# A change to a kernel

A Trainium2 kernel in Tile. Each change is traced through the code before it is run; then its result is given, and at the end why.

## The kernel

This version passes the check below. Parts that the changes do not touch are left out, as marked.

~~~python
from contextlib import ExitStack, nullcontext
import concourse.bass as bass
import concourse.tile as tile
from concourse import bass_isa, mybir
from concourse.masks import make_identity
from concourse._compat import with_exitstack
F32 = mybir.dt.float32
F8 = mybir.dt.float8e4
AF = mybir.ActivationFunctionType
ALU = mybir.AluOpType
AX = mybir.AxisListType
P = 128
HEADS = 4
HD = P // HEADS
RS = 16
STEP = RS - 2
NR = (P - RS) // STEP + 1
NT = RS * RS
RB = 4
LB = 8
NBLK = P // RB
NU2 = NBLK // 2
QW = P + 2
LN_EPS = 1e-5
BN_EPS = 1e-5
ROUND = 12582912.0
N_TAPS = 25
MAX_SCORE = 64.0
GR = 16
CW = P // 2
KD = 2 * (GR + 4)
NCK = 8
MANUAL = {mybir.EngineType.PE, mybir.EngineType.Activation, mybir.EngineType.DVE, mybir.EngineType.SP}
def row_chunks(start, stop, n=RB):
    return [(r, min(n, stop - r)) for r in range(start, stop, n)]
@with_exitstack
def layers(
# ... lines 38 to 63 left out
):
    nc = tc.nc
    B = x.shape[0]
    PSUM = bass.MemoryType.PSUM
    tag = "s" if safe else "f"
    const = ctx.enter_context(tc.tile_pool(name=f"const_{tag}", bufs=1))
    dram = ctx.enter_context(
        tc.tile_pool(name=f"dram_{tag}", bufs=1, space=bass.MemoryType.DRAM)
    )
    xf_d = [dram.tile([P, P * P], F32, name=f"xf_d{b}") for b in range(B)]
    y2_d = [dram.tile([P + 4, 2, 2 * P, CW], F32, name=f"y2_d{b}") for b in range(B)]
    cv_d = [dram.tile([P // GR, 2 * P, GR * P], F32, name=f"cv_d{b}") for b in range(B)]
    dw_d = dram.tile([2 * NCK, KD, 3, 16 * 32], F32, name="dw_d")
    pad_d = dram.tile([2 * GR + 3, 7, 2 * P], F32, name="pad_d")
    band_d = dram.tile([32, 3, KD, 2 * P], F32, name="band_d")
    c1_d = [dram.tile([P, P * P], F32, name=f"c1_d{b}") for b in range(B - 1)]
    id_d = [dram.tile([P, P * P], F32, name=f"id_d{b}") for b in range(B)]
    vectors, used = const.tile([P, 24], F32, name="vectors"), [0]
    def vector(v, name):
        n = v.shape[0] // P
        t = vectors[:, used[0] : used[0] + n]
        used[0] += n
        nc.sync.dma_start(out=t, in_=v.rearrange("(h p) -> p h", p=P))
        return t
    nc.scalar.preload_act_table_set("natural_log_exp_and_others")
    ident = const.tile([P, P], F32, name="ident")
    make_identity(nc, ident)
    ones = const.tile([P, HD], F32, name="ones")
    nc.vector.memset(ones, 1.0)
    eps_t = const.tile([P, 1], F32, name="eps_t")
    nc.vector.memset(eps_t, LN_EPS)
    mhalf = const.tile([P, 2], F32, name="mhalf")
    nc.vector.memset(mhalf, -0.5)
    wqkv = const.tile([P, 3 * P], F32, name="wqkv")
    nc.sync.dma_start(out=wqkv, in_=w_qkv)
    g1, b1 = vector(ln1_g, "g1"), vector(ln1_b, "b1")
    wo = const.tile([P, P], F32, name="wo")
# ... lines 101 to 103 left out
    wp0 = const.tile([P, 2, P], F32, name="wp0")
    nc.sync.dma_start(out=wp0, in_=w_p0.rearrange("p (h m) -> p h m", h=2))
    bp0 = vector(b_p0, "bp0")
    with (
        tc.tile_pool(name=f"prep_{tag}", bufs=1) as prep,
        tc.tile_pool(name=f"ps_p_{tag}", bufs=1, space=PSUM) as ps_p,
    ):
        center = prep.tile([P, P], F32, name="center")
        nc.vector.tensor_scalar(center, ident, -1.0 / P, None, ALU.add)
        nc.vector.tensor_scalar(wqkv[:, :P], wqkv[:, :P], float(HD) ** -0.5, None, ALU.mult)
        pb = ps_p.tile([P, 8], F32, name="pb")
        qb = const.tile([P, 1], F32, name="qb")
        nc.tensor.matmul(pb[:, 0:1], wqkv[:, :P], b1, start=True, stop=True)
        nc.vector.tensor_copy(qb, pb[:, 0:1])
        bv = prep.tile([P, 1], F32, name="bv")
# ... lines 119 to 127 left out
        for w in (wqkv, wp0.rearrange("p h m -> p (h m)")):
            n = w.shape[1]
            pw = ps_p.tile([P, 3 * P], F32, name="pw")
            nc.tensor.matmul(pw[:, :n], center, w, start=True, stop=True)
            nc.vector.tensor_copy(w, pw[:, :n])
    quad = const.tile([P, HEADS], F32, name="quad")
    nc.vector.tensor_reduce(quad, ident.rearrange("p (q d) -> p q d", d=32), AX.X, ALU.add)
    bands = [(b, i) for b in range(B) for i in range(NR)]
    units = [(b, g, 4) for b in range(B - 1) for g in (0, 4)] + [(B - 1, g, n) for g, n in ((0, 4), (4, 2), (6, 2))]
    sctx = ctx.enter_context(ExitStack())
    stp = sctx.enter_context(tc.tile_pool(name=f"st0_{tag}", bufs=1))
    st0 = stp.tile([P, NCK, 2, 4, len(units), 6], F32, name="st0")
    mvp = stp.tile([P, 2, NCK * 2 * 4], F32, name="mvp")
    def chunk_stats(k):
        flat = st0[:, k].rearrange("p a j n s -> p (a j) (n s)")
        for m in range(8):
            nc.vector.bn_aggr(mvp[:, :, 8 * k + m], flat[:, m, :])
    with ExitStack() as actx:
        pool = lambda name, bufs, **k: actx.enter_context(
            tc.tile_pool(name=f"{name}_{tag}", bufs=bufs, **k)
        )
        rp, op = pool("rp", 2), pool("op", 2)
        y2p = pool("y2p", 1)
        work, dev, xnp, xfp = pool("work", 1), pool("dev", 2), pool("xnp", 3), pool("xfp", 2)
        rowp = pool("rowp", 4, space=bass.MemoryType.DRAM)
        small = pool("small", 6)
        ps_s, ps_o, ps_m = (pool(n, k, space=PSUM) for n, k in (("ps_s", 1), ("ps_o", 1), ("ps_m", 3)))
        bctx = actx.enter_context(ExitStack())
        pool = lambda name, bufs: bctx.enter_context(tc.tile_pool(name=f"{name}_{tag}", bufs=bufs))
        xp, yp, sums = pool("xp", 2), pool("yp", 2), pool("sums", 1)
        up, wp, cp = pool("up", 3), pool("wp", 2), pool("cp", 3)
        att, attn_t, attn_v = pool("att", 2 if safe else 4), pool("attn_t", 2), pool("attn_v", 2)
        y2t = [[y2p.tile([P, RB, 2, CW], F32, name=f"y2_{h}{n}") for n in range(2)] for h in range(2)]
        stores = []
        xb, xr, yr, qs, kr, ob = {}, {}, {}, {}, {}, {}
        def scratch(n):
            return up.tile([P, 32 * CW], F32, name="u")[:, :n]
        def band_matrices():
            held = {}
            def zeros():
                zero = scratch(2 * 2 * 2 * CW)
                nc.gpsimd.memset(zero, 0.0)
                held["taps"] = taps = scratch(2 * P)[:N_TAPS]
                nc.sync.dma_start(out=taps, in_=dw_k.rearrange("c o i j -> (o i j) c"))
                n = (2 * GR + 3) * 7 * 2 * P // P
                nc.sync.dma_start(
                    out=pad_d.rearrange("y x c -> (y x c)").rearrange("(p n) -> p n", p=P),
                    in_=zero[:, :n],
                )
                held["zero"] = zero
            def edges(b):
                for d in (y2_d[b][0:2], y2_d[b][P + 2 :]):
                    nc.sync.dma_start(
                        out=d.rearrange("r e c x -> (r e c x)").rearrange("(p n) -> p n", p=P),
                        in_=held["zero"],
                    )
            def padded_taps():
                for dy in range(5):
                    nc.sync.dma_start(
                        out=pad_d[GR - 1 + dy, 1:6, :], in_=held["taps"][5 * dy : 5 * dy + 5, :]
                    )
            def by_outputs(ro):
                for eo in range(2):
                    nc.sync.dma_start(
                        out=band_d[2 * ro + eo].rearrange("s (r e) c -> s r (e c)", e=2),
                        in_=bass.AP(
                            pad_d.tensor,
                            pad_d[GR - 1 - ro, 1 - eo, 0:1].offset,
                            [[4 * P, 3], [7 * 2 * P, GR + 4], [1, 4 * P]],
                        ),
                    )
            def load(c, s):
                by_m = scratch(32 * 64)[:KD].rearrange("p (m c) -> p m c", m=32)
                nc.sync.dma_start(
                    out=by_m, in_=band_d[:, s, :, c : c + 64].rearrange("m p c -> p m c")
                )
                held[c, s] = by_m
# ... lines 205 to 218 left out
            def several(*steps):
                def run_all():
                    for s in steps:
                        s()
                return run_all
            each = lambda f, args: [lambda a=a: f(*a) for a in args]
            pieces = [(c, s) for c in range(0, 2 * P, 64) for s in range(3)]
            steps = [zeros, *each(edges, [(b,) for b in range(B)]), padded_taps, lambda: None]
            steps += each(by_outputs, [(ro,) for ro in range(GR)])
            steps += [lambda: None, lambda: load(*pieces[0])]
            for n, p in enumerate(pieces):
                steps.append(
                    several(lambda p=p: turn(*p, 0), *each(load, pieces[n + 1 : n + 2]))
                )
                steps.append(lambda p=p: turn(*p, 1))
            return steps
        def quantised(n, w):
            q = const.tile([P, 9, P], F8, name=f"wq{n}")
            ks = const.tile([P, 1], F32, name=f"kscale{n}")
            wq.append(q)
            kscale.append(ks)
            held = {}
            def load():
                held["w"] = scratch(9 * P)
                nc.sync.dma_start(out=held["w"], in_=w)
            def largest():
                am = small.tile([P, 1], F32, name="am", bufs=2)
                nc.vector.tensor_reduce(am, held["w"], AX.X, ALU.max, apply_absolute_value=True)
                held["row"] = row = rowp.tile([4, 256], F32, name="row")
                store(row[0:1, :P].rearrange("a p -> p a"), am)
            def spread():
                row = held["row"]
                held["am"] = dev.tile([P, 256], F32, name="rstd")[:, :P]
                nc.sync.dma_start(out=held["am"], in_=bass.AP(row.tensor, row.offset, [[0, P], [1, P]]))
            def scales():
                alpha = held["alpha"] = small.tile([P, 1], F32, name="alpha", bufs=2)
                nc.vector.tensor_reduce(alpha, held["am"], AX.X, ALU.max)
                nc.vector.tensor_scalar(alpha, alpha, 1e-12, None, ALU.add)
                nc.vector.tensor_scalar(ks, alpha, 1.0 / 105.0, None, ALU.mult)
                held["ra"] = small.tile([P, 1], F32, name="ra", bufs=2)
                nc.vector.reciprocal(held["ra"], alpha)
            def clip():
                nc.vector.tensor_scalar(held["w"], held["w"], held["ra"], 1.0, ALU.mult, ALU.min)
            def widen():
                nc.vector.tensor_scalar(held["w"], held["w"], -1.0, 7.0, ALU.max, ALU.mult)
            def to_int():
                nc.vector.tensor_scalar(held["w"], held["w"], ROUND, None, ALU.add)
            def to_f8():
                nc.vector.tensor_scalar(
                    q.rearrange("p t o -> p (t o)"), held["w"], ROUND, None, ALU.subtract, saturate=False
                )
            def clip_all():
                scales()
                clip()
            return [load, largest, spread, clip_all, widen, to_int, to_f8]
        def selector(room):
            sel = room[:, : 4 * P].rearrange("p (q m) -> p q m", m=P)
            firsts = ident[:, 0:P:32]
            nc.vector.tensor_copy(
                sel, bass.AP(firsts.tensor, firsts.offset, [firsts.ap[0], firsts.ap[1], [0, P]])
            )
            return sel
        def normalise(src, n, sel=None):
            held = {}
            w = n // 4
            def squares():
                held["sq"] = sq = work.tile([P, LB * P], F32, name="sq")
                nc.scalar.activation(sq[:, :n], src(), AF.Square)
            def variance():
                ps = ps_m.tile([P, 2, 256], F32, name="pm")
                for m, v in enumerate((src(), held.pop("sq"))):
                    for q in range(4):
                        nc.tensor.matmul(
# ... lines 292 to 294 left out
                held["rstd"] = rstd = dev.tile([P, 256], F32, name="rstd")
# ... lines 296 to 301 left out
            def deviation():
                rstd = held.pop("rstd")[:, :w]
                nc.scalar.activation(rstd, rstd, AF.Ln, bias=eps_t)
                nc.scalar.activation(rstd, rstd, AF.Exp, scale=-0.5)
                if sel is not None:
                    held["rstd"] = rstd
                    return
                held["row"] = row = rowp.tile([4, 256], F32, name="row")
                nc.scalar.dma_start(out=row[:, :w], in_=rstd[0:P:32, :])
            def spread():
                if sel is not None:
                    rstd = held.pop("rstd")
                    held["all"] = [ps_m.tile([P, 2, n // 4], F32, name="pm") for _ in range(2)]
# ... lines 315 to 318 left out
                    held["xn"] = xnp.tile([P, LB * P], F32, name="xn")
                    return
                row = held.pop("row")
                held["xn"] = xn = xnp.tile([P, LB * P], F32, name="xn")
# ... lines 323 to 326 left out
            def scaled():
                xn = held.pop("xn")
                halves = [xn[:, hh * n // 2 : (hh + 1) * n // 2] for hh in range(2)]
                for hh, t in enumerate(halves):
                    by = held["all"][hh].rearrange("p q w -> p (q w)") if sel is not None else t
                    nc.vector.tensor_tensor(t, by, src()[:, hh * n // 2 : (hh + 1) * n // 2], ALU.mult)
                return halves
            return squares, variance, deviation, spread, scaled
        def store(out, in_):
            stores.append((out, in_))
        def flush(n, engine=nc.sync):
            for out, in_ in stores[:n]:
                engine.dma_start(out=out, in_=in_)
            del stores[:n]
        def product(out, w, v):
            for q in range(4):
                m = slice(32 * q, 32 * q + 32)
                nc.tensor.matmul(out[m], w[:, m], v, start=True, stop=True)
        def rows_of(t, r, n):
            return t[:, r : r + n, :].rearrange("p r c -> p (r c)")
        def windows(a, n):
            a = a[:, : n * P]
            return bass.AP(a.tensor, a.offset, [a.ap[0], [STEP, NR], [P, n], [1, RS]])
        def load_rows(pool, name, t, r, n):
            b, i = bands[t]
            xt = pool.tile([P, LB * P], F32, name=name)
            nc.sync.dma_start(
                out=xt[:, : n * P].rearrange("p (r c) -> p r c", c=P),
                in_=x[b, :, i * STEP + r : i * STEP + r + n, :],
            )
            return xt
        def row_blocks(t):
            return row_chunks(0 if bands[t][1] == 0 else 2, RS, LB)
        def load_ahead(t, n):
            if t + 1 < len(bands):
                nxt = row_blocks(t + 1)[n]
                xb[t + 1, nxt[0]] = load_rows(xp, "xt", t + 1, *nxt)
        def ln1_begin(t):
            b, i = bands[t]
            qs[t] = yp.tile([P, RS, P], F32, name="q")
            if i:
                nc.gpsimd.tensor_copy(rows_of(qs[t], 0, 2), rows_of(qs[t - 1], RS - 2, 2))
            for held, name in ((yr, "yr"), (kr, "kr")):
                held[t] = yp.tile([P, NR, RS, RS], F32, name=name)
                if i:
                    nc.gpsimd.tensor_copy(
                        held[t][:, :, 0:2, :], held[t - 1][:, :, RS - 2 :, :]
                    )
        def ln1_chunks(t, sel=None):
            chunks = []
            for at, (r, n) in enumerate(row_blocks(t)):
# ... lines 378 to 381 left out
                def second(r=r, n=n, at=at, held=held, scaled=scaled):
                    held["xn"] = scaled()
                    load_ahead(t, at)
                    for hh in range(2):
                        nc.gpsimd.tensor_copy(
                            yr[t][:, :, r + hh * n // 2 : r + (hh + 1) * n // 2, :],
                            windows(held["xn"][hh], n // 2),
                        )
                def project(m, hh, r=r, n=n // 2, held=held):
                    r = r + hh * n
                    pm = ps_m.tile([P, 512], F32, name="pm")
                    product(pm[:, : n * P], wqkv[:, m * P : (m + 1) * P], held["xn"][hh])
                    if m:
                        nc.scalar.copy(kr[t][:, :, r : r + n, :], windows(pm, n))
                    else:
                        nc.scalar.activation(
                            rows_of(qs[t], r, n), pm[:, : n * P], AF.Identity, bias=qb
                        )
                chunks.append(
                    [squares, variance, deviation, spread, second]
                    + [lambda p=project, m=m, hh=hh: p(m, hh) for hh in range(2) for m in range(2)]
                )
            return chunks
        def post_begin(t):
            b, i = bands[t]
            rows = RS if i == NR - 1 else STEP
            o = ob[t]
            if i:
                nc.gpsimd.tensor_tensor(o[:, 0:2, :], o[:, 0:2, :], ob[t - 1][:, RS - 2 :, :], ALU.add)
                nc.gpsimd.tensor_scalar(o[:, 0:2, :], o[:, 0:2, :], 0.5, 1.0, ALU.mult, ALU.mult)
            seam = o[:, :rows, STEP : STEP * NR].rearrange("p r (j c) -> p r j c", c=STEP)[:, :, :, 0:2]
            nc.gpsimd.tensor_scalar(seam, seam, 0.5, 1.0, ALU.mult, ALU.mult)
        def finished(t):
            return row_chunks(0, RS if bands[t][1] == NR - 1 else STEP, LB)
        def fetch(t, n):
            xr[t, n] = load_rows(rp, "xr", t, *finished(t)[n])
        def post_chunks(t, sel=None):
            b, i = bands[t]
            chunks = []
            for at, (r, n) in enumerate(finished(t)):
                held = {}
                squares, variance, deviation, spread, scaled = normalise(
                    lambda n=n, held=held: held["xf"][:, : n * P], n * P, sel
                )
                def project(hh, r=r, n=n, at=at, held=held):
                    if hh == 0:
                        held["xf"] = xfp.tile([P, LB * P], F32, name="xf")
                    px = slice(hh * n // 2 * P, (hh + 1) * n // 2 * P)
                    pm = ps_m.tile([P, 512], F32, name="pm")
                    po = pm[:, : n // 2 * P]
                    product(po, wo, rows_of(ob[t], r + hh * n // 2, n // 2))
                    nc.vector.scalar_tensor_tensor(
                        held["xf"][:, px], po, bo, xr[t, at][:, px], ALU.add, ALU.add
                    )
                    if hh:
                        store(
                            xf_d[b][:, (i * STEP + r) * P : (i * STEP + r + n) * P],
                            held["xf"][:, : n * P],
                        )
                def second(held=held, scaled=scaled):
                    held["xn"] = scaled()
                def p0(h, hh, r=r, n=n // 2, held=held):
                    row = i * STEP + r + hh * n
                    pm = ps_m.tile([P, 512], F32, name="pm")
                    product(pm[:, : n * P], wp0[:, h, :], held["xn"][hh])
                    y = y2t[h].pop(0)
                    y2t[h].append(y)
                    nc.scalar.activation(
                        y[:, :n],
                        pm[:, : n * P].rearrange("p (r c e) -> p r e c", r=n, e=2),
                        AF.Identity, bias=bp0[:, h : h + 1],
                    )
                    store(
                        y2_d[b][row + 2 : row + n + 2, :, h * P : (h + 1) * P, :].rearrange(
                            "r e p x -> p (r e) x"
                        ),
                        y[:, :n].rearrange("p r e x -> p (r e) x"),
                    )
                chunks.append(
                    [lambda p=project: p(0), lambda p=project: p(1), squares, variance, deviation, spread, second]
                    + [lambda p=p0, h=h, hh=hh: p(h, hh) for hh in range(2) for h in range(2)]
                )
            return chunks
        def weights(wt, k, jj, n, dma):
            for half in range(2):
                dma(
                    out=wt[64 * half : 64 * half + KD].rearrange("p s c m -> p s (c m)"),
                    in_=dw_d[2 * k + half, :, :, 256 * jj : 256 * (jj + n)],
                )
        def depthwise(outs, wt, ut, n):
            for j in range(n // 4):
                for s, (a, z) in ((1, (0, CW)), (0, (1, CW)), (2, (0, CW - 1))):
                    for half in range(2):
                        hs = slice(64 * half, 64 * half + KD)
                        for q in range(4):
                            c = 4 * j + q
                            nc.tensor.matmul(
                                outs[half][32 * q : 32 * q + 32, j, :, a:z],
                                wt[hs, s, c, :], ut[hs, :, c, a + s - 1 : z + s - 1],
                                start=(s == 1), stop=(s == 2),
                            )
        def input_of(b, g, ng, ch, n, a, z):
            return bass.AP(
                y2_d[b].tensor,
                y2_d[b][GR * g + a, 0, ch, 0:1].offset,
                [[2 * P * CW, 2 * (z - a)], [GR * 2 * 2 * P * CW, ng], [1, n * CW]],
            )
        def conv_steps(n, ahead=2):
            b, g0, ng = units[n]
            nc_ = min(8, 32 // ng)
            tiles = [(k, jj, c) for k in range(NCK) for jj in range(2) for c in range(0, 8, nc_)]
            steps, U, W = [], {}, {}
            nj = nc_ // 4
            def load_weights(at):
                if at == len(tiles):
                    return
                k, jj, c = tiles[at]
                if c == 0:
                    W[k, jj] = wp.tile([P, 3, 8, 32], F32, name="w")
                    weights(W[k, jj], k, jj, 1, nc.sync.dma_start)
            def load(at):
                k, jj, c = tiles[at]
                ut = up.tile([P, 32 * CW], F32, name="u")[:, : ng * nc_ * CW]
                U[at] = ut = ut.rearrange("p (g c x) -> p g c x", g=ng, c=nc_)
                for half in range(2):
                    ch = 32 * k + 16 * half + 8 * jj + c
                    for a, z in ((0, GR), (GR, GR + 4)):
                        nc.sync.dma_start(
                            out=ut[64 * half + 2 * a : 64 * half + 2 * z].rearrange(
                                "p g c x -> p g (c x)"
                            ),
                            in_=input_of(b, g0, ng, ch, nc_, a, z),
                        )
            def products(at):
                k, jj, c0 = tiles[at]
                ut, wt = U.pop(at), W[k, jj]
                pc = [ps_m.tile([P, nj, ng, CW], F32, name="pm") for _ in range(2)]
                depthwise(pc, wt[:, :, c0:], ut, nc_)
                for half in range(2):
                    cv = cp.tile([P, nj, ng, CW], F32, name="c")
                    nc.scalar.copy(
                        cv.rearrange("p j g x -> p (j g x)"), pc[half].rearrange("p j g x -> p (j g x)")
                    )
                    for j in range(nj):
                        nc.vector.bn_stats(
                            st0[:, k, half, 2 * jj + c0 // 4 + j, n, :], cv[:, j].rearrange("p g x -> p (g x)")
                        )
                        ch = 32 * k + 16 * half + 8 * jj + c0 + 4 * j
                        store(
                            bass.AP(
                                cv_d[b].tensor,
                                cv_d[b][g0, ch, 0:1].offset,
                                [[CW, P], [2 * P * GR * P, ng], [1, CW]],
                            ),
                            cv[:, j],
                        )
            def begin():
                load_weights(0)
                for at in range(ahead):
                    load(at)
            steps.append(begin)
            for at in range(len(tiles)):
                def one(at=at):
                    load_weights(at + 1)
                    if at + ahead < len(tiles):
                        load(at + ahead)
                    products(at)
                steps.append(one)
            return steps
        def conv_rest(n, w_t, u_t, c_t):
            b, g0, ng = units[n]
            early = 3
            at = GR + 2
            def load(k, a, z, g, m):
                for half in range(2):
                    ch = 32 * k + 16 * half
                    nc.sync.dma_start(
                        out=U[k][64 * half + 2 * a : 64 * half + 2 * z, g : g + m].rearrange(
                            "p g c x -> p g (c x)"
                        ),
                        in_=input_of(b, g0 + g, m, ch, 16, a, z),
                    )
            U = [u_t.tile([P, ng, 16, CW], F32, name=f"u{k}") for k in range(NCK)]
            W = [w_t.tile([P, 3, 16, 32], F32, name=f"w{k}") for k in range(NCK)]
            for k in range(NCK):
                weights(W[k], k, 0, 2, nc.gpsimd.dma_start)
            for k in range(early):
                load(k, 0, at, 0, 1)
            def late(k):
                if k < early:
                    load(k, 0, at, 1, 1)
                    load(k, at, GR + 4, 0, ng)
                else:
                    load(k, 0, GR, 0, ng)
                    load(k, GR, GR + 4, 0, ng)
            def step(k):
                sc = ps_s.tile([P, 2, 2, NT], F32, name=f"sc{k % 2}")
# ... lines 579 to 583 left out
                for half in range(2):
                    cv = c_t.tile([P, 4, ng, CW], F32, name="c", bufs=3)
# ... lines 586 to 593 left out
                    for g in range(ng):
                        engine.dma_start(
                            out=bass.AP(
                                cv_d[b].tensor,
                                cv_d[b][g0 + g, 32 * k + 16 * half, 0:1].offset,
                                [[CW, P], [4 * GR * P, 4], [1, CW]],
                            ),
                            in_=cv[:, :, g],
                        )
            def run_all():
                for k in range(4):
                    late(k)
                for k in range(NCK):
                    step(k)
                    chunk_stats(k)
                    if k + 4 < NCK:
                        late(k + 4)
            return run_all
        def attention(t):
            b, i = bands[t]
            S = {}
            def begin():
                ob[t] = op.tile([P, RS, P], F32, name="ob")
            def queries(j, hs, r=0, n=RS):
                return qs[t][hs, r : r + n, j * STEP : j * STEP + RS]
            def region(src, j):
                return src[t][:, j].rearrange("p r c -> p (r c)")
            def values_in(j):
                two = range(j, min(j + 2, NR))
                pv = ps_m.tile([P, 2, 2, P], F32, name="pm")
                for m in range(len(two)):
                    for c in range(2):
                        product(
                            pv[:, m, c, :], region(yr, j + m)[:, c * P : (c + 1) * P], wqkv[:, 2 * P :]
                        )
                v = attn_v.tile([P, 2, 2, P], F32, name="v")
                nc.scalar.copy(v[:, : len(two)], pv[:, : len(two)])
                for m in range(len(two)):
                    S["v", j + m] = v[:, m]
            def scores(j):
                sc = [ps_s.tile([P, 2, 2, NT], F32, name=f"sc{p}") for p in range(2)]
# ... lines 635 to 643 left out
                for p in range(2):
                    pt = att.tile([P, 2, 2, NT], F32, name="pt")
                    nc.scalar.activation(pt, sc[p], AF.Exp)
                    S["pt", j].append(pt)
            def halves(j):
                S["sm", j] = []
                for p in range(2):
                    sm = sums.tile([P, 2, NT], F32, name=f"sm{p}")
                    pt = S["pt", j][p]
                    add = nc.vector.tensor_tensor if p else nc.gpsimd.tensor_tensor
                    add(sm, pt[:, :, 0, :], pt[:, :, 1, :], ALU.add)
                    S["sm", j].append(sm)
            def scores_safe(j):
                S["pt", j] = [att.tile([P, 2, 2, NT], F32, name="pt") for p in range(2)]
                qt = attn_t.tile([P, NT], F32, name="rd")
# ... lines 659 to 661 left out
                for h in range(HEADS):
                    hs = slice(h * HD, (h + 1) * HD)
                    sc = ps_s.tile([P, 2, 2, NT], F32, name=f"sc{h % 2}")
# ... lines 665 to 670 left out
                    nmax = small.tile([P, 2], F32, name="nmax")
                    nc.vector.tensor_reduce(nmax, sc[:, 0], AX.X, ALU.max, negate=True)
                    pr = attn_t.tile([P, 2, NT], F32, name="pr")
                    den = small.tile([P, 2], F32, name="den")
# ... lines 675 to 690 left out
            def values(j):
                pt, v = S.pop(("pt", j)), S.pop(("v", j))
                po = ps_o.tile([P, 2, NT], F32, name="po")
                for kc in range(2):
# ... lines 695 to 700 left out
                if not safe:
                    sm = S.pop(("sm", j))
                    for h in range(HEADS):
                        hs = slice(h * HD, (h + 1) * HD)
# ... lines 705 to 709 left out
                part = attn_t.tile([P, RS, 2], F32, name="part")
# ... lines 711 to 714 left out
                else:
                    rd = sums.tile([P, NT], F32, name="rd")
# ... lines 717 to 728 left out
        def beside(t, sel=None):
            one = list(early) if t else ln1_chunks(1)
            early[:] = ln1_chunks(t + 2) if t + 2 < T else []
            two = post_chunks(t - 1, sel) if t else []
            if t >= 2:
                b, i = bands[t - 2]
                if i in ((4, 6) if b == B - 1 else (4, NR - 1)):
                    waiting.append(conv_steps(2 * b + (i > 4)))
            last = T - NR + 6
            while t > NR and waiting:
                todo.extend(waiting.pop(0))
            if t <= NR:
                n = -(-len(todo) // (NR + 1 - t))
            elif t < last:
                n = min(len(todo), -(-left_over[0] // (last - t)))
                left_over[0] -= n
            else:
                n = len(todo) // 2 if t == last else len(todo)
            conv = [todo.pop(0) for _ in range(n)]
            a1, a2 = one if one else ([None] * 9,) * 2
            b1, b2 = two if two else ([None] * 11,) * 2
            if t == T:
                return [
                    *conv, *left, *b1[:2], *b2[:2], b1[2], b1[3], b2[2], b2[3], b1[4], b2[4], b1[5], b2[5],
                    b1[6], *b1[7:], b2[6], *b2[7:],
                ]
            c = [[] for _ in range(NR)]
            d = [[] for _ in range(NR)]
            for j in sorted((1, 3, 5, 7, 8, 4, 6, 2, 0)[: len(conv)]):
                c[j] = [conv.pop(0)]
                d[j] = [conv.pop(0)] if j and len(conv) > NR - 1 - j else []
            x1 = lambda: fetch(t, 0)
            x2 = lambda: fetch(t, 1)
            apart = t + 1 < last
            f, left[:] = list(left), [*(b1[9:] if apart else []), *b2[7:]]
            g = 3 if t < last else len(f)
            s1 = early[0][0] if early else None
            plan = [
                ([a1[1]], [], f[:g], [*c[0], a1[2]]),
# ... lines 768 to 776 left out
            if t == 0:
                plan[0] = ([], [], [], [*c[0], *a1[:3]])
            if t <= NR:
                left[:] = [*b1[9:], *b2[7:]]
                full = (f[:3], f[3:], b1[:2], a1[5:7], a1[7:], b2[:2], a2[5:7], a2[7:], b1[7:9])
                plan = [(one, two, w, four) for (one, two, three, four), w in zip(plan, full)]
            return [(one, two, three, four + d[j]) for j, (one, two, three, four) in enumerate(plan)]
        def run(steps):
            for s in steps:
                if s:
                    n = len(stores)
                    s()
                    flush(n)
        T = len(bands)
        todo, waiting, left, early = [], [], [], []
        left_over = [2 * (B - 1) * (2 * NCK + 1)]
        wq, kscale = [], []
        one, two = quantised(0, w1), quantised(1, w2)
        for n in range(len(one) + 1):
            todo += one[n : n + 1] + two[max(n - 1, 0) : n]
        todo += band_matrices()
        for blk in row_blocks(0):
            xb[0, blk[0]] = load_rows(xp, "xt", 0, *blk)
        bng, bnb = vector(bn_g, "bng"), vector(bn_b, "bnb")
        wp2 = const.tile([P, 2, P], F32, name="wp2")
# ... lines 802 to 805 left out
        with nullcontext() if safe else tc.manual_schedule(engines=MANUAL):
            ln1_begin(0)
            sel = selector(scratch(4 * P))
            for steps in zip(*ln1_chunks(0, sel)):
                run(steps)
            last = None
            for t in range(T):
                flush(len(stores))
                scores, halves, values_in, values = attention(t)
                if t + 1 < T:
                    ln1_begin(t + 1)
                for j, side in enumerate(beside(t)):
                    scores(j)
                    if last:
                        last()
                    run(side[0])
                    halves(j)
                    if j == 0 and t:
                        post_begin(t - 1)
                    run(side[1])
# ... lines 826 to 828 left out
                    run(side[3])
                    last = lambda j=j, values=values: values(j)
            last()
            assert not todo
            flush(len(stores))
            post_begin(T - 1)
            bctx.close()
            pools = [actx.enter_context(tc.tile_pool(name=f"late{n}_{tag}", bufs=n)) for n in (1, 2)]
            run(left)
            left.clear()
            flush(len(stores))
            rest = conv_rest(len(units) - 1, pools[0], pools[0], pools[1])
            run(beside(T, selector(pools[0].tile([P, 4 * P], F32, name="sel"))))
            flush(len(stores))
            rest()
    def affine(mean, var, n, gamma, beta, name):
        rs = const.tile([P, n], F32, name=f"rs{name}")
        nc.vector.tensor_scalar(rs, var, BN_EPS, None, ALU.add)
        nc.gpsimd.tensor_tensor(rs, rs, mhalf[:, :n], ALU.pow)
        scale = const.tile([P, n], F32, name=f"scale{name}")
        nc.vector.tensor_tensor(scale, rs, gamma, ALU.mult)
        shift = const.tile([P, n], F32, name=f"shift{name}")
        nc.vector.tensor_tensor(shift, mean, scale, ALU.mult)
        nc.vector.tensor_tensor(shift, beta, shift, ALU.subtract)
        return scale, shift
    def batchnorm(st, gamma, beta, ks, times, name):
        mv = const.tile([P, 2], F32, name=f"mv{name}")
        ks2 = const.tile([P, 1], F32, name=f"ks2{name}")
        gk = const.tile([P, 2], F32, name=f"gk{name}")
        bt = const.tile([P, 1], F32, name=f"bt{name}")
        at = B * NBLK - 8
        def before():
            nc.vector.tensor_tensor(ks2, ks, ks, ALU.mult)
            for n, sign in enumerate((1.0, -1.0)):
                nc.vector.tensor_scalar(gk[:, n : n + 1], gamma, ks, sign * times, ALU.mult, ALU.mult)
            nc.vector.tensor_scalar(bt, beta, times, None, ALU.mult)
        def most():
            nc.vector.bn_aggr(mv, st[:, :at, :].rearrange("p c s -> p (c s)"))
            half = at * RB * P / 2.0
            for n in range(2):
                e = st[:, at - 1, 3 * n : 3 * n + 3]
                nc.vector.memset(e[:, 0:1], half)
                nc.vector.tensor_copy(e[:, 1:2], mv[:, 0:1])
                nc.vector.tensor_scalar(e[:, 2:3], mv[:, 1:2], half, None, ALU.mult)
        def rest():
            nc.vector.bn_aggr(mv, st[:, at - 1 :, :].rearrange("p c s -> p (c s)"))
            rs = const.tile([P, 1], F32, name=f"rs{name}")
            nc.vector.tensor_scalar(rs, mv[:, 1:2], ks2, BN_EPS, ALU.mult, ALU.add)
            nc.gpsimd.tensor_tensor(rs, rs, mhalf[:, :1], ALU.pow)
            scale = const.tile([P, 2], F32, name=f"scale{name}")
            nc.vector.tensor_scalar(scale, gk, rs, None, ALU.mult)
            shift = const.tile([P, 1], F32, name=f"shift{name}")
            nc.vector.scalar_tensor_tensor(
                shift, mv[:, 0:1], scale[:, 1:2], bt, ALU.mult, ALU.add
            )
            return scale[:, 0:1], shift
        return before, most, rest
    mv0 = const.tile([P, 2, 2], F32, name="mv0")
    with (
        nullcontext() if safe else tc.manual_schedule(engines=MANUAL),
        tc.tile_pool(name=f"bn0_{tag}", bufs=1) as bn0,
        tc.tile_pool(name=f"ps_q_{tag}", bufs=1, space=PSUM) as ps_q,
    ):
        nk = NCK * 2 * 4
        mv = mvp
        sq = bn0.tile([P, nk], F32, name="sqp")
        nc.vector.tensor_tensor(sq, mv[:, 0, :], mv[:, 0, :], ALU.mult)
        nc.vector.tensor_tensor(mv[:, 1, :], mv[:, 1, :], sq, ALU.add)
        all1 = bn0.tile([P, 1], F32, name="all1")
        nc.vector.memset(all1, 1.0 / 32)
        pq = ps_q.tile([P, 2, 2], F32, name="pq")
        ex = bn0.tile([P, 2, nk, 4], F32, name="ex")
# ... lines 901 to 915 left out
        sq0 = bn0.tile([P, 2], F32, name="sq0")
# ... lines 917 to 920 left out
    if not safe:
        with (
            tc.tile_pool(name="prep2", bufs=1) as prep,
            tc.tile_pool(name="ps_p2", bufs=1, space=PSUM) as ps_p,
        ):
            sq = prep.tile([P, 2 * P], F32, name="sq")
            nc.vector.tensor_tensor(sq, wqkv[:, : 2 * P], wqkv[:, : 2 * P], ALU.mult)
            all1 = prep.tile([P, P], F32, name="all1")
            nc.vector.memset(all1, 1.0)
            pn = ps_p.tile([P, 2 * P], F32, name="pn")
            nc.tensor.matmul(pn, all1, sq, start=True, stop=True)
            norm = prep.tile([P, 2 * HEADS], F32, name="norm")
# ... lines 933 to 935 left out
            mask = prep.tile([P, HEADS], F32, name="mask")
# ... lines 937 to 939 left out
            qb2 = prep.tile([P, 1], F32, name="qb2")
            nc.vector.tensor_tensor(qb2, qb, qb, ALU.mult)
            nc.vector.tensor_scalar(mask, mask, qb2, None, ALU.mult)
            pq = ps_p.tile([P, HEADS], F32, name="pq")
            nc.tensor.matmul(pq, all1, mask, start=True, stop=True)
            bound = prep.tile([P, HEADS], F32, name="bound")
# ... lines 946 to 948 left out
            top = prep.tile([P, 1], F32, name="top")
# ... lines 950 to 953 left out
    st1 = const.tile([P, B * NBLK, 6], F32, name="st1")
    st2 = const.tile([P, B * NBLK, 6], F32, name="st2")
    q1p = ctx.enter_context(tc.tile_pool(name="q1p", bufs=1))
    def padded(pool, name):
        q = pool.tile([P, QW, QW], F8, name=name)
        nc.gpsimd.memset(q[:, 0, :], 0.0)
        nc.gpsimd.memset(q[:, QW - 1, :], 0.0)
        nc.gpsimd.memset(q[:, 1 : QW - 1, 0:1], 0.0)
        nc.gpsimd.memset(q[:, 1 : QW - 1, QW - 1 :], 0.0)
        return q
    U = 2 * RB * P
    units = [(b, k) for b in range(B) for k in range(NU2)]
    def pixels(k):
        return slice(k * U, (k + 1) * U)
    def rows_in(q, k):
        return q[:, 1 + 2 * RB * k : 1 + 2 * RB * (k + 1), 1 : 1 + P]
    def conv3x3(pool, n, w):
        b, k = units[n]
        pc = pool.tile([P, 2, RB, P], F32, name="pc")
        for h in range(2):
            r = (2 * k + h) * RB
            for t in range(9):
                dy, dx = divmod(t, 3)
                nc.tensor.matmul(
                    pc[:, h], w[:, t, :], q1[b][:, r + dy : r + dy + RB, dx : dx + P],
                    start=(t == 0), stop=(t == 8),
                )
        return pc.rearrange("p h r c -> p h (r c)")
    def stats_of(st, n, pc):
        for h in range(2):
            nc.vector.bn_stats(st[:, 2 * n + h, :], pc[:, h])
    def to_int(q, a):
        nc.vector.tensor_scalar(
            q, a.rearrange("p (r c) -> p r c", c=P), ROUND, None, ALU.subtract, saturate=False
        )
    c1_s = q1p.tile([P, P * P], F32, name="c1_s")
# ... lines 990 to 992 left out
    def gelu_stage():
        with (
            tc.tile_pool(name="ld", bufs=3) as ld,
            tc.tile_pool(name="bw", bufs=2) as bw,
            tc.tile_pool(name="ps_b", bufs=2, space=PSUM) as ps_b,
            tc.tile_pool(name="ps_c", bufs=2, space=PSUM) as ps_c,
        ):
            loaded, stores = {}, []
            def load(n):
                b, k = units[n]
                cv = ld.tile([P, 2, U], F32, name="cv")
                nc.sync.dma_start(
                    out=cv,
                    in_=cv_d[b][k // 2].rearrange("(h p) n -> p h n", p=P)[:, :, pixels(k % 2)],
                )
                loaded[n] = [cv]
            def load_xf(n):
                b, k = units[n]
                xf = ld.tile([P, U], F32, name="xfl")
                nc.sync.dma_start(out=xf, in_=xf_d[b][:, pixels(k)])
                loaded[n].append(xf)
            def gelus(n):
                for px in (slice(0, U // 2), slice(U // 2, U)) if n == 0 else (slice(0, U),):
                    cv = loaded[n][0][:, :, px]
                    for h in range(2):
                        nc.scalar.activation(
                            cv[:, h], cv[:, h], AF.Gelu, bias=sh0[:, h : h + 1], scale=sc0[:, h : h + 1]
                        )
                    nc.scalar.activation(cv, cv, AF.Gelu)
            def second_projection(n):
                b, k = units[n]
                cv, xf = loaded.pop(n)
                pb = ps_b.tile([P, 2, RB * P], F32, name="pb")
# ... lines 1026 to 1031 left out
                y = bw.tile([P, U], F32, name="y")
# ... lines 1033 to 1038 left out
                a = bw.tile([P, U], F32, name="a")
# ... lines 1040 to 1042 left out
            def quantise(n, a):
                b, k = units[n]
                nc.vector.tensor_scalar(a, a, 15.0, ROUND, ALU.mult, ALU.add)
                to_int(rows_in(q1[b], k), a)
            def keep(n, pc):
                b, k = units[n]
                c = c1_s[:, pixels(k)] if b == B - 1 else bw.tile([P, U], F32, name="c1")
                nc.scalar.copy(c, pc.rearrange("p h n -> p (h n)"))
                if b < B - 1:
                    stores.append((c1_d[b][:, pixels(k)], c))
# ... lines 1053 to 1080 left out
    def last_stages():
        with (
            tc.tile_pool(name="fp", bufs=3) as fp,
            tc.tile_pool(name="zp", bufs=4) as zp,
            tc.tile_pool(name="idp", bufs=8) as idp,
            tc.tile_pool(name="ps_d", bufs=4, space=PSUM) as ps_d,
        ):
# ... lines 1088 to 1092 left out
            def load_first(n):
                b, k = units[n]
                if b == B - 1:
                    firsts[n] = c1_s[:, pixels(k)]
                else:
                    firsts[n] = fp.tile([P, U], F32, name="c1l")
                    nc.sync.dma_start(out=firsts[n], in_=c1_d[b][:, pixels(k)])
            def load_id(at):
                b, k = units[order[at]]
                idt[at] = idp.tile([P, U], F32, name="idt")
                nc.sync.dma_start(out=idt[at], in_=id_d[b][:, pixels(k)])
# ... lines 1104 to 1133 left out
            for at, n in enumerate(order):
                b, k = units[n]
                pc = conv3x3(ps_d, n, wq[1]).rearrange("p h n -> p (h n)") if b < B - 1 else c1_s[:, pixels(k)]
                z = zp.tile([P, U], F32, name="z")
# ... lines 1138 to 1147 left out
def conv_seq_kernel(tc: tile.TileContext, *args: bass.AP):
    nc = tc.nc
    with tc.tile_pool(name="flag", bufs=1) as fp:
        flag = fp.tile([1, 1], mybir.dt.int32, name="flag")
        layers(tc, False, flag, *args)
        large = nc.values_load(flag[0:1, 0:1])
        with tc.If(large > 0):
            layers(tc, True, flag, *args)
_INS = [
# ... lines 1157 to 1161 left out
def kernel(**inputs):
# ... lines 1163 to 1169 left out
    for name in _INS:
# ... lines 1171 to 1176 left out
        args.append(nc.dram_tensor(f"in_{name}_dram", a.shape, _mybir.dt.from_np(a.dtype), kind="ExternalInput").ap())
    args.append(nc.dram_tensor("out_0_dram", tuple(inputs["x"].shape), _mybir.dt.float32, kind="ExternalOutput").ap())
# ... lines 1179 to 1183 left out
~~~

## The check

Each version is built for the chip and then run in the instruction-level simulator with its race detector on. The run must end, and the outputs must be finite and agree with the reference within bounds. A version can fail by a data race, a semaphore race, a deadlock, NaN or inf, wrong values, a read of memory that it has not written, or a refusal by the build. The simulator fills memory that was never written with NaN and refuses most reads of bytes that still belong to an earlier tile. Tile gives a tile its slot at its first write; tiles of one tag take their slots in the order in which the code first writes them, while other ready work may be reordered; a deadlock over slots is found when the kernel is built. The race detector takes semaphore waits and drains, with what follows from them, as order. Queue order serves between TensorE's matmuls and transposes, except in the row-tile case below; on another engine it does not order a compute instruction's write after an earlier compute instruction's read, whatever the distance. It also counts as data races, when nothing orders them, two engines on one PSUM bank and 32-partition quadrant, reads included; two matmuls from different row tiles of one tiling mode into one bank and quadrant; and two Pool instructions in which different Q7 cores both read or both write the same 16 partitions, the cores being counted from each operand's start partition. A wait on an engine's compute instruction covers its earlier compute instructions. Most reads of SBUF or PSUM bytes last written under another tensor's name are refused, padding included.

## Change 1, to the kernel above

~~~diff
--- before.py
+++ after.py
@@ -133,7 +133,8 @@
     quad = const.tile([P, HEADS], F32, name="quad")
     nc.vector.tensor_reduce(quad, ident.rearrange("p (q d) -> p q d", d=32), AX.X, ALU.add)
     bands = [(b, i) for b in range(B) for i in range(NR)]
-    units = [(b, g, 4) for b in range(B - 1) for g in (0, 4)] + [(B - 1, g, n) for g, n in ((0, 4), (4, 2), (6, 2))]
+    units = [(b, 0, P // GR) for b in range(B - 2)]
+    units += [(b, g, n) for b, g, n in ((B - 2, 0, 4), (B - 2, 4, 4), (B - 1, 0, 4), (B - 1, 4, 2), (B - 1, 6, 2))]
     sctx = ctx.enter_context(ExitStack())
     stp = sctx.enter_context(tc.tile_pool(name=f"st0_{tag}", bufs=1))
     st0 = stp.tile([P, NCK, 2, 4, len(units), 6], F32, name="st0")
@@ -155,7 +156,7 @@
         bctx = actx.enter_context(ExitStack())
         pool = lambda name, bufs: bctx.enter_context(tc.tile_pool(name=f"{name}_{tag}", bufs=bufs))
         xp, yp, sums = pool("xp", 2), pool("yp", 2), pool("sums", 1)
-        up, wp, cp = pool("up", 3), pool("wp", 2), pool("cp", 3)
+        up, cp = pool("up", 3), pool("cp", 3)
         att, attn_t, attn_v = pool("att", 2 if safe else 4), pool("attn_t", 2), pool("attn_v", 2)
         y2t = [[y2p.tile([P, RB, 2, CW], F32, name=f"y2_{h}{n}") for n in range(2)] for h in range(2)]
         stores = []
@@ -492,15 +493,11 @@
             tiles = [(k, jj, c) for k in range(NCK) for jj in range(2) for c in range(0, 8, nc_)]
             steps, U, W = [], {}, {}
             nj = nc_ // 4
-            def load_weights(at):
-                if at == len(tiles):
-                    return
+            def load(at):
                 k, jj, c = tiles[at]
                 if c == 0:
-                    W[k, jj] = wp.tile([P, 3, 8, 32], F32, name="w")
+                    W[k, jj] = up.tile([P, 3, 8, 32], F32, name="w")
                     weights(W[k, jj], k, jj, 1, nc.sync.dma_start)
-            def load(at):
-                k, jj, c = tiles[at]
                 ut = up.tile([P, 32 * CW], F32, name="u")[:, : ng * nc_ * CW]
                 U[at] = ut = ut.rearrange("p (g c x) -> p g c x", g=ng, c=nc_)
                 for half in range(2):
@@ -536,13 +533,11 @@
                             cv[:, j],
                         )
             def begin():
-                load_weights(0)
                 for at in range(ahead):
                     load(at)
             steps.append(begin)
             for at in range(len(tiles)):
                 def one(at=at):
-                    load_weights(at + 1)
                     if at + ahead < len(tiles):
                         load(at + ahead)
                     products(at)
@@ -732,16 +727,16 @@
             two = post_chunks(t - 1, sel) if t else []
             if t >= 2:
                 b, i = bands[t - 2]
-                if i in ((4, 6) if b == B - 1 else (4, NR - 1)):
-                    waiting.append(conv_steps(2 * b + (i > 4)))
+                if (b, i) in ready:
+                    todo.extend(conv_steps(ready[b, i]))
             last = T - NR + 6
-            while t > NR and waiting:
-                todo.extend(waiting.pop(0))
             if t <= NR:
                 n = -(-len(todo) // (NR + 1 - t))
             elif t < last:
-                n = min(len(todo), -(-left_over[0] // (last - t)))
-                left_over[0] -= n
+                whole, at = 4 * NCK + 1, t - NR
+                due = whole * at // NR if at <= NR else whole + (2 * whole + 1) * (at - NR) // (last - 2 * NR - 1)
+                n = min(len(todo), due - taken[0])
+                taken[0] += n
             else:
                 n = len(todo) // 2 if t == last else len(todo)
             conv = [todo.pop(0) for _ in range(n)]
@@ -761,7 +756,7 @@
             x2 = lambda: fetch(t, 1)
             apart = t + 1 < last
             f, left[:] = list(left), [*(b1[9:] if apart else []), *b2[7:]]
-            g = 3 if t < last else len(f)
+            g = len(f) if t >= 2 and bands[t - 2] in ready else 3
             s1 = early[0][0] if early else None
             plan = [
                 ([a1[1]], [], f[:g], [*c[0], a1[2]]),
@@ -788,8 +783,9 @@
                     s()
                     flush(n)
         T = len(bands)
-        todo, waiting, left, early = [], [], [], []
-        left_over = [2 * (B - 1) * (2 * NCK + 1)]
+        todo, left, early, taken = [], [], [], [0]
+        ends = [(b, NR - 1) for b in range(B - 2)] + [(B - 2, 4), (B - 2, NR - 1), (B - 1, 4), (B - 1, 6)]
+        ready = {at: n for n, at in enumerate(ends)}
         wq, kscale = [], []
         one, two = quantised(0, w1), quantised(1, w2)
         for n in range(len(one) + 1):
~~~

### Trace

1. Hunks, in order.
 - `units`: batches below B-2 get one unit of P // GR = 8 row groups. Batch B-2 keeps two units of 4, and batch B-1 keeps 4, 2, 2. This sets the shape of `st0`.
 - Pool `wp` (bufs 2, tag "w") goes.
 - `load_weights` is folded into `load`, so tag "w" now lives in `up` with 3 slots.
 - `begin` and `one` lose their `load_weights` calls.
 - `beside`: `waiting` becomes `ready`, `left_over` becomes `taken` and `due`, and `g` gets a new condition.
 - `ends` and `ready` are created.

2. What is B? `x.shape[0]` is not printed. NR = (128-16)//14+1 = 9, T = 9B, last = 9B-3. The new total due at t = last-1 is whole + 2*whole+1 = 33+67 = 100. Units of batches below B-1 have 33(B-2)+34 steps, which is 100 at B = 4. The divisor last-2NR-1 is then 14, a sensible span. B = 4 fits, so T = 36 and last = 33.

3. Unit shape with ng = 8. `nc_ = min(8, 32 // ng)` = 4, nj = 1. Tiles are 8*2*2 = 32, so with `begin` there are 33 steps = 4*NCK+1. `ut` is 8*4*64 = 2048 elements, exactly 32*CW. The PSUM tile [P, 1, 8, 64] is 512 fp32 = 2 KiB, one bank. The s = 1 matmul streams 8*64 = 512 columns, the limit; s = 0 and s = 2 stream 504. `cv` is 512 elements, as before.

4. Do channels land right? For c0 = 4, `wt[:, :, c0:]` gives channels 4..7 and `depthwise(..., n=4)` uses c = 0..3. `load` takes ch = 32k+16half+8jj+c and the store takes the same with 4j, j = 0. The stats index `2 * jj + c0 // 4 + j` gives 0..3. All agree.

5. Bounds. `input_of` for g = 7, a = 16, z = 20 reaches row 112+19 = 131, the last of P+4 = 132. The store's group stride 2*P*GR*P is one group of `cv_d`, so 8 groups fill it exactly. Closed.

6. Statistics. `st0` has 7 units. `ends` = (0,8),(1,8),(2,4),(2,8),(3,4),(3,6) map to 0..5, and `conv_rest(len(units) - 1)` is unit 6 = (3,6,2). Every [k, half, j, n] record is written. Is a 512-element record mixed with 256 and 128 ones safe? The old list already mixed 256 and 128 in one `bn_aggr`, whose records hold counts (`batchnorm` writes a count `half` itself). The means stay weighted.

7. Weight slots. At ng = 4 each tile has its own w. `one(at)` runs `load(at+2)` and then `products(at)`. At at = 0, slots 0 and 1 are held from `begin` and w2 takes slot 2. At at = 1, w3 needs slot 0, last read by products(0), already written earlier. At at = 13, w15 needs the slot of w12, read by products(12). At at = 14 and 15 nothing is loaded, and the next `begin` needs slots read by finished products. With 2 slots this would deadlock; with 3 every wait points backwards. At ng = 8 a w serves two tiles: `load(2i)` allocates it, `load(2i+1)` skips it, and `products` looks up `W[k, jj]`, always present. At most two w are live. The "u" slots follow the same rhythm as before.

8. Space. Removed: 2*3072 = 6144 bytes. Added: 3*3072 = 9216. `st0` costs 64*24 = 1536 bytes per unit and goes from 9 units to 7, -3072. The net is 0 at B = 4 while these pools are open. Later pools meet a smaller `st0`. PSUM is unchanged.

9. The schedule by hand. Unit 0 is ready at bands index 8, t = 10: due = 33*1//9 = 3. At t = 18, due = 33. At t = 19 unit 1 arrives and due = 33+67//14 = 37, n = 4. At t = 23 due is 56. At t = 24 unit 2 arrives, due 61, and its `begin` (step 67) is popped at t = 26. At t = 28 unit 3 arrives, due 80; its `begin` (step 84) comes at t = 29. At t = 32 due = 100, todo empty. At t = 33 there are 17 steps: 8 run, then 9 at t = 34. At t = 35, 17 steps: c takes 9 and d takes one at each j = 1..8, total 17. Nothing drops, and `assert not todo` holds. For t <= 9 only preparation steps are in todo, drained at t = 9.

10. Does a conv read y2 rows before the code writes them? The dangerous places are t = 10 and t = 19, where `begin` comes in the same t the unit becomes ready. Unit 0 needs every row of batch 0, the last from band 8, whose last p0 steps are carried in `left`. There `bands[t - 2] in ready`, so g = len(f) and all six run in plan[0]'s third list. With n = 3 or 4, `sorted((1, 3, 5, ...))` leaves c[0] empty and `begin` sits in c[1]. `run` flushes earlier stores after each step, so the pending last store goes out in the steps between. Rows 0, 1, 130, 131 come from `edges`, drained by t = 9.

11. At t = 35 `begin` is in c[0], right after f. The last store, rows 95..97 for h = 1, may still be pending. `begin` loads channels 0..31 only, which belong to h = 0, whose store was flushed by the following p0. The flush after `begin` sends h = 1 well before k = 4 is loaded. The condition holds at t = 35 because (3,6) is in `ready`.

12. At t = 34 g falls from len(f) to 3, since (3,5) is not ready. The conv running is unit 4, rows up to 65, long stored, so delaying one p0 store of band 5 harms no read. Where f[g:] goes is in left-out lines of `beside`, not guessed. At t = 32 the old code already combined g = 3 with `apart` false.

13. At t = T `beside` returns before `g`; `bands[34]` is (3,7), not in `ready`. Left-out lines of `turn` might name `wp`; nothing printed shows it.

14. Matmul groups. Each half writes its own pm tile, so within one call the two 64-row tiles never share a bank. `start=(s == 1)` covers all 512 columns of each quadrant first. The Trainium skill's PSUM page says first_mm clears the bank on the written quadrants; with nj = 1 no second group follows in the bank. Closed.

15. Weighing. No fault is found. The riskiest access is unit 0's and unit 1's `load` of the final y2 rows at t = 10 and t = 19, closed by `g = len(f) if t >= 2 and bands[t - 2] in ready else 3`. The second is the w slot, closed by three slots in `up`. The forecast is a pass, with the residue in the hidden plan lines.

Verdict before the run: it passes the check (chance of passing: 87 in 100).

### Result

The version passed the check. It also gave the right result on a Trainium2 chip.

## Why change 1 passed

A near version produced NaN or inf:

~~~text
NonfiniteError: y2_d0_68 has 1024 nan elements, 1.5625%
~~~

From that version to this one:

~~~diff
--- before.py
+++ after.py
@@ -757,5 +757,5 @@
             apart = t + 1 < last
             f, left[:] = list(left), [*(b1[9:] if apart else []), *b2[7:]]
-            g = 3 if t < last else len(f)
+            g = len(f) if t >= 2 and bands[t - 2] in ready else 3
             s1 = early[0][0] if early else None
             plan = [
~~~

The most fragile place is the first load of a one-piece unit at t = 10 and t = 19. Such a unit reads every row of its batch. It becomes ready in the iteration that still carries six p0 steps of the batch's last band in `left`. `begin` is in c[1]. `g = len(f) if t >= 2 and bands[t - 2] in ready else 3` puts all six into plan[0]'s `f[:g]`. `run` sends their stores before that load. This rule comes from the code: the store must be issued before the load that reads its rows.

The near version kept `g = 3 if t < last else len(f)`. At t = 10 only three of the six steps ran in `f[:g]`. The half-0 step for image rows 124..127, which writes y2 rows 126..129, was not among them. The load of group 7 with (0, GR) reads y2 rows 112..127. Rows 126 and 127 were unwritten: 2 rows * 2 parities * 4 channels * 64 = 1024 elements, of 32 * 8 * 256 = 65536, or 1.5625%. Both figures match the message, which names `y2_d0`.

In the kernel before the change, g = 3 was harmless there: unit 0 covered groups 0..3, and unit 1's `begin` came 17 steps later.

The trace in hindsight. Step 10 decided it, naming the load at t = 10 and the `g` line, which the near run confirms. One slip there: "The dangerous places are t = 10 and t = 19, where `begin` comes in the same t" leaves out t = 33, where unit 4 becomes ready and its `begin` is in c[1] (n = 17 // 2 = 8); bands[31] is in `ready`, so g = len(f) holds there too. Step 11 covers t = 35. Step 7's remark "With 2 slots this would deadlock" is not shown by either run: the printed code only makes the third w's DMA wait for `products(0)`, whose own inputs are already loaded. The other counts hold: 33 steps, due 3, 37, 100, a net space change of 0. Step 2 inferred B = 4. Steps 12 and 13 left doubts on left-out lines, the place of `f[g:]` and any use of `wp` in `turn`; the pass settles both for this build.

To carry over. When a work unit is merged so that it needs later rows, check in the iteration where it becomes ready that every deferred store of those rows is issued before its first load.
